# A change to a kernel

A Trainium2 kernel in raw Bass. Each change is traced through the code before it is run; then its result is given, and at the end why.

## The inputs

From the reference program:

~~~python
kernel_name = 'mk_vit_tower_cls_d1_tok_img512_r4_086c2f'
~~~

The reference program's inputs, by name, type and shape:

~~~text
x: float32 [64, 2, 104, 104]
cls_tok: float32 [1, 1, 128]
L0_tok_gamma: float32 [10, 104, 104]
L0_tok_beta: float32 [10, 104, 104]
L0_tok_W: float32 [128, 10, 8, 8]
L0_tok_b: float32 [128]
L0_attn_Wq: float32 [128, 128]
L0_attn_Wk: float32 [128, 128]
L0_attn_Wv: float32 [128, 128]
L0_attn_memory0: float32 [128, 128]
L0_ffn_W: float32 [7, 160, 160]
L0_ffn_b: float32 [7, 160]
~~~

## The kernel

This version passes the check below. Parts that the changes do not touch are left out, as marked.

~~~python
from contextlib import ExitStack
import concourse.bass as bass
from concourse import mybir
F32 = mybir.dt.float32
F32R = mybir.dt.float32r
ALU = mybir.AluOpType
ACT = mybir.ActivationFunctionType
AX = mybir.AxisListType
P = 128
B = 64
E = 128
S = 104
HALF = 4
N = S // (2 * HALF)
PATCHES = N * N
SHIFTS = 5
LR = 0.01
LN_EPS = 1e-5
TOK_EPS = 1e-7
PIXELS = 2 * SHIFTS * S * S
TILES = (PATCHES + 1) // 2
PER_GROUP = 4
# ... lines 23 to 29 stand in the diff
ROW_SLOTS = 4
ROW = (N + N + 1) * B
RING = 2 * N
G_SLOTS = 10
VALUE_SLOTS = 6
STATE_SLOTS = 4
H_SLOTS = 4
H2_SLOTS = 4
OUT_SLOTS = 3
PRODUCTS = 3
TERM_ROWS = PRODUCTS * TOKENS * 2
STAT_CHUNKS = [(0, 28), (28, 24), (52, 12), (64, 16), (80, 12), (92, 12)]
STATS = [(0, 4, "mid", 3), (100, 4, "mid", 3), (0, 4, "edge", 2), (100, 4, "edge", 2),
         (4, 48, "edge", 3), (52, 48, "edge", 3)] + [(4 * q, 4, "mid", 5) for q in range(1, 25)]
WQ, WK, WV, MEM, IDENT, SAME, BIAS, OWN = range(8)
def tokens_of(g):
    return range(TOKENS * g, min(TOKENS * g + TOKENS, PATCHES))
def tiles_of(g):
    return range(PER_GROUP * g, min(PER_GROUP * g + PER_GROUP, TILES))
def pieces(g):
    cuts, out = [tokens_of(g)[0], tokens_of(g)[-1] + 1], []
    cuts[1:1] = [t for t in tokens_of(g)[1:] if t % RING == 0]
    for a, z in zip(cuts, cuts[1:]):
        mid = a + (z - a + 1) // 2 if z - a > 4 else z
        out += [(a, mid - a)] + ([(mid, z - mid)] if mid < z else [])
# ... lines 55 to 78 stand in the diff
        def sb(name, shape, dtype=F32):
            return ctx.enter_context(nc.sbuf_tensor(name, shape, dtype))
        def pb(name):
            return ctx.enter_context(nc.psum_tensor(name, [P, 512], F32))
        def sem(name):
            return ctx.enter_context(nc.semaphore(name))
        images = sb("images", [P, S, S])
        rows = sb("rows", [P, ROW_SLOTS, 2 * N + 1, B])
        gam = sb("gam", [P, SHIFTS, PATCHES])
        bet = sb("bet", [P, SHIFTS, PATCHES])
        wt = sb("wt", [P, SHIFTS, E])
        small = sb("small", [P, 8, E])
        scaled = sb("scaled", [P, SHIFTS, RING, B])
        g_t = sb("g_t", [P, G_SLOTS, COLS])
        g_high = sb("g_high", [P, 2, COLS], F32R)
        g_low = sb("g_low", [P, 2, COLS], F32R)
        values = sb("values", [P, VALUE_SLOTS, 2, E])
        mixed = sb("mixed", [P, VALUE_SLOTS, 2, E])
        state = sb("state", [P, STATE_SLOTS, 2, E])
# ... lines 98 to 106 stand in the diff
        wq_c = sb("wq_c", [P, E])
        wk_c = sb("wk_c", [P, E])
        w_stats = sb("w_stats", [P, 2, 6])
        w_mv = sb("w_mv", [P, 2, 2])
# ... lines 111 to 119 stand in the diff
        cls_col = sb("cls_col", [P, 1])
        cls_t = sb("cls_t", [P, P])
        cls_h = sb("cls_h", [P, E])
        cls_h2 = sb("cls_h2", [P, E])
        cls_result = sb("cls_result", [P, E])
        ln1_stats = sb("ln1_stats", [P, TILES + 1, 6])
        ln1_mv = sb("ln1_mv", [P, TILES + 1, 2])
        ln1_var = sb("ln1_var", [P, TILES + 1])
        rho = sb("rho", [P, TILES + 1])
        ln2_stats = sb("ln2_stats", [P, TILES + 1, 6])
# ... lines 130 to 137 left out
        h2 = [spare[:, (H_SLOTS + i) * width:(H_SLOTS + i + 1) * width] for i in range(H2_SLOTS)]
        result = [spare[:, (H_SLOTS + H2_SLOTS + i) * width:(H_SLOTS + H2_SLOTS + i + 1) * width]
                  for i in range(OUT_SLOTS)]
        conv_ps = [pb("conv0"), pb("conv1")]
        turn_ps = pb("turn")
        vr_ps = pb("vr_ps")
# ... lines 144 to 149 stand in the diff
        weight_in = sem("weight_in")
        beta_in = sem("beta_in")
        first_offsets_in = sem("first_offsets_in")
        row_in = [sem(f"row_in{i}") for i in range(ROW_SLOTS)]
        images_in = [sem(f"images_in{i}") for i in range(len(STAT_CHUNKS))]
        terms_parked = sem("terms_parked")
        terms_in = sem("terms_in")
        mixed_in = [sem(f"mixed_in{i}") for i in range(VALUE_SLOTS)]
        stored = [sem(f"stored{i}") for i in range(OUT_SLOTS)]
        cls_stored = sem("cls_stored")
        consts_ready = sem("consts_ready")
        zeros_ready = sem("zeros_ready")
        cls_padded = sem("cls_padded")
        weight_stats_done = sem("weight_stats_done")
        weight_means_ready = sem("weight_means_ready")
        centered = sem("centered")
        products_done = sem("products_done")
        w_vr_ready = sem("w_vr_ready")
        w_high_ready = sem("w_high_ready")
        w_low_ready = sem("w_low_ready")
        cls_t_ready = sem("cls_t_ready")
# ... lines 171 to 173 left out
        terms_zero = sem("terms_zero")
        stats_step = sem("stats_step")
        sums_ready = sem("sums_ready")
        image_sums_done = sem("image_sums_done")
        image_var_ready = sem("image_var_ready")
        image_power_ready = sem("image_power_ready")
        scale_parts_step = sem("scale_parts_step")
        scale_cols_zero = sem("scale_cols_zero")
        scale_cols_ready = sem("scale_cols_ready")
        scale_rows_done = sem("scale_rows_done")
        own_scales_ready = sem("own_scales_ready")
        scaled_first = sem("scaled_first")
# ... lines 186 to 198 left out
        rho_ready = sem("rho_ready")
        vr_done = sem("vr_done")
        vr_ready = sem("vr_ready")
        state_done = sem("state_done")
        state_ready = sem("state_ready")
        out_done = sem("out_done")
        h2_ready = sem("h2_ready")
        ln2_stats_ready = sem("ln2_stats_ready")
# ... lines 207 to 215 left out
        def wait_scaled(eng, s, a, n):
            last = (a + n - 1) // N
            if a // N == 0:
                eng.wait_ge(scaled_first, s + 1)
            if last > 0:
                eng.wait_ge(scaled_rows, SHIFTS * (last - 1) + s + 1)
        def wait_group(eng, g):
            if g < EARLY:
# ... lines 224 to 226 left out
        def tile_of(buf, slots, t):
            at = (t % PER_GROUP) * E
            return buf[t // PER_GROUP % slots][:, at:at + E]
        def scale_shift(eng, r, s):
            offsets = (r if s < 3 else r - 1) % ROW_SLOTS
            right = N + (s - 1) % 2
            window = rows[:, r % ROW_SLOTS, 0:N] if s == 0 else rows[:, offsets, right:right + N]
            gains = gam[:, s, r * N:r * N + N].unsqueeze(2).to_broadcast([P, N, B])
            at = r % 2 * N
            return eng.tensor_tensor(scaled[:, s, at:at + N], window, gains, ALU.mult)
        block = ctx.enter_context(nc.Block())
        @block.sync
        def _(sp):
            def load_row(r):
                if r >= ROW_SLOTS:
                    sp.wait_ge(scaled_rows, SHIFTS * (r - 3))
                sp.dma_start(rows[:, r % ROW_SLOTS], x_windows[:, r]).then_inc(row_in[r % ROW_SLOTS], 16)
            def load_images(i):
                row, count = STAT_CHUNKS[i]
                sp.dma_start(images[:, row:row + count], x_rows[:, row:row + count]).then_inc(images_in[i], 16)
            def mix(t):
                sp.wait_ge(vr_ready, tile_no(t))
                if t >= 0:
                    sp.dma_start(mixed[0:B, t % VALUE_SLOTS], values[0:B, t % VALUE_SLOTS]).then_inc(
                        mixed_in[t % VALUE_SLOTS], 16)
                if t + 1 < TILES:
                    after = (t + 1) % VALUE_SLOTS
                    sp.dma_start(mixed[B:P, after], values[B:P, t % VALUE_SLOTS]).then_inc(mixed_in[after], 16)
            def store(g):
                sp.wait_ge(result_ready, g + 1)
                count = len(tiles_of(g))
                block_of = result[g % OUT_SLOTS].rearrange("p (k e) -> p k e", e=E)
                for half in range(2 if count > 1 else 1):
# ... lines 260 to 271 stand in the diff
                load_images(i)
# ... lines 273 to 281 stand in the diff
                    next_row += 1
                if 0 <= t + PER_GROUP < TILES:
                    mix(t + PER_GROUP)
                if t % PER_GROUP == 0 and t // PER_GROUP >= 3:
                    g = t // PER_GROUP - 3
                    if g == 0:
                        sp.wait_ge(result_ready, 1)
                        sp.dma_start(out[:, 0], cls_result[B:P]).then_inc(cls_stored, 16)
                    store(g)
            for g in range((TILES + 1) // PER_GROUP - 2, GROUPS):
                store(g)
            for i in range(OUT_SLOTS):
                total = sum(16 * (2 if len(tiles_of(g)) > 1 else 1) for g in range(GROUPS) if g % OUT_SLOTS == i)
                sp.wait_ge(stored[i], total)
            sp.wait_ge(cls_stored, 16)
        @block.tensor
        def _(pe):
            def conv(item):
                g, s, a, n = item
# ... lines 301 to 303 left out
                at, first = (a - tokens_of(g)[0]) * B, s == 0 and a == tokens_of(g)[0]
                last = pe.matmul(conv_ps[g % 2][:, at:at + n * B], wt[:, s], scaled[:, s, a % RING:a % RING + n],
                                 start=first, stop=(g < EARLY and s == SHIFTS - 1), skip_group_check=True)
                if a + n == tokens_of(g)[-1] + 1:
                    last.then_inc(conv_step, 1)
                    if s == SHIFTS - 1 and g >= EARLY:
                        cols = len(tokens_of(g)) * B
                        pe.matmul(conv_ps[g % 2][:, 0:cols], terms[:, g], own_scales[:, 0:cols], start=False, stop=True,
                                  skip_group_check=True).then_inc(group_done, 1)
            def conv_shifts(g, a, z):
                for item in conv_items(g):
                    if a <= item[1] < z:
                        conv(item)
            def late_conv(t, half):
                share = [i for i, st in enumerate(ITEM_STEPS) if st == t]
                mid = (len(share) + 1) // 2
                for i in share[:mid] if half == 0 else share[mid:]:
                    conv(LATE_ITEMS[i])
            def early(g):
                if g > 0:
                    pe.wait_ge(g_whole, g)
                pe.matmul(terms_ps[:, 0:COLS], terms[:, g], own_scales[:], start=True, stop=True).then_inc(early_terms, 1)
            def turn(g):
# ... lines 327 to 329 left out
                for i in range(len(tiles_of(g))):
                    last = pe.transpose(turn_ps[:, i * E:i * E + E], g_t[:, g % G_SLOTS, i * E:i * E + E], small[:, IDENT])
                last.then_inc(turned, 1)
            def vr(t):
                g, at = t // PER_GROUP, (t % PER_GROUP) * E
                pe.wait_ge(low_ready, g + 1)
                pe.wait_ge(vr_ready, tile_no(t) - 1)
                for i, (x, w) in enumerate(((g_low, w_high), (g_high, w_low), (g_high, w_high))):
                    last = pe.matmul(vr_ps[:, 0:2 * E], x[:, g % 2, at:at + E], w[:], start=(i == 0), stop=(i == 2))
                last.then_inc(vr_done, 1)
            def update(t):
                pe.wait_ge(state_ready, tile_no(t) - 1)
                pe.wait_ge(mixed_in[t % VALUE_SLOTS], 32 * (t // VALUE_SLOTS + 1))
                last = pe.matmul(state_ps[:, 0:E], mixed[:, t % VALUE_SLOTS, 0], mixed[:, t % VALUE_SLOTS, 1],
                                 start=False, stop=False, skip_group_check=True)
                if t < TILES - 1:
                    last = pe.matmul(state_ps[:, E:2 * E], values[:, t % VALUE_SLOTS, 0], values[:, t % VALUE_SLOTS, 1],
                                     start=False, stop=False, skip_group_check=True)
                last.then_inc(state_done, 1)
            def read(t):
                pe.wait_ge(state_ready, tile_no(t))
                if t > 0:
                    pe.wait_ge(h2_ready, tile_no(t - 2))
                at = (t % PER_GROUP) * E
                pe.matmul(out_ps[t % 2][:, 0:2 * E], g_t[:, t // PER_GROUP % G_SLOTS, at:at + E],
                          state[:, t % STATE_SLOTS], start=True, stop=True).then_inc(out_done, 1)
            def step(t):
# ... lines 357 to 365 stand in the diff
                    early(g + LEAD + 1)
# ... lines 367 to 372 stand in the diff
            pe.matmul(out_ps[0][:, E:2 * E], center[:], small[:, WV], start=True, stop=True,
# ... lines 374 to 388 stand in the diff
            for blk, ps in enumerate((turn_ps, terms_ps)):
                count = P if blk == 0 else PATCHES - P
                for kind, table in enumerate((bet, gam)):
                    for s in range(SHIFTS):
                        last = pe.matmul(ps[0:count, kind * E:kind * E + E], table[:, s, blk * P:blk * P + count],
                                         wt[:, s], start=(kind == 0 and s == 0), stop=(kind == 1 and s == SHIFTS - 1),
                                         skip_group_check=True)
                    if kind == 0:
# ... lines 397 to 417 stand in the diff
            early(0)
            for t in range(START, TILES):
                step(t)
        @block.scalar
        def _(act):
            def group_out(g):
                cols = len(tokens_of(g)) * B
                if g < EARLY:
                    act.wait_ge(conv_step, SHIFTS * (g + 1))
                else:
                    act.wait_ge(group_done, g - EARLY + 1)
                if g >= G_SLOTS:
                    act.wait_ge(out_done, tile_no(tiles_of(g - G_SLOTS)[-1]))
                act.copy(g_t[:, g % G_SLOTS, 0:cols], conv_ps[g % 2][:, 0:cols]).then_inc(g_ready, 1)
            def high(g):
                wait_group(act, g)
                if g >= 2:
                    act.wait_ge(vr_done, tile_no(tiles_of(g - 2)[-1]))
                cols = len(tiles_of(g)) * E
                act.copy(g_high[:, g % 2, 0:cols], g_t[:, g % G_SLOTS, 0:cols]).then_inc(high_ready, 1)
            def rows_out(g):
                act.wait_ge(turned, g + 1)
                if g >= H_SLOTS:
                    act.wait_ge(h2_ready, tile_no(tiles_of(g - H_SLOTS)[-1]))
                cols = len(tiles_of(g)) * E
                act.activation(h[g % H_SLOTS][:, 0:cols], turn_ps[:, 0:cols], ACT.Identity,
                               scale=moments[:, 4:5]).then_inc(h_ready, 1)
            def values_out(t):
                act.wait_ge(vr_done, tile_no(t))
                act.wait_ge(rho_ready, t // PER_GROUP + 2)
                act.activation(values[:, t % VALUE_SLOTS].rearrange("p a e -> p (a e)"), vr_ps[:, 0:2 * E], ACT.Identity,
                               scale=rho[:, t + 1:t + 2]).then_inc(vr_ready, 1)
            def state_out(t):
                act.wait_ge(state_done, tile_no(t))
                act.copy(state[:, t % STATE_SLOTS].rearrange("p a e -> p (a e)"),
                         state_ps[:, 0:2 * E]).then_inc(state_ready, 1)
            def finish(t):
# ... lines 455 to 458 left out
                last = act.activation(tile_of(result, OUT_SLOTS, t), tile_of(h2, H2_SLOTS, t), ACT.Identity,
                                      scale=ln2_gain[:, t + 1:t + 2], bias=ln2_shift[:, t + 1:t + 2])
                if t == tiles_of(g)[-1]:
                    last.then_inc(result_ready, 1)
            def finish_cls():
                act.wait_ge(ln2_affine_ready, 1)
                act.activation(cls_result[:], cls_h2[:], ACT.Identity, scale=ln2_gain[:, 0:1], bias=ln2_shift[:, 0:1])
            def step(t):
# ... lines 467 to 469 left out
                if i == 0 and g + LEAD < GROUPS:
# ... lines 471 to 475 left out
                if t >= 0 and i == 0 and g + LEAD < GROUPS:
                    rows_out(g + LEAD)
                if i == 1 and g >= 2:
                    for k in tiles_of(g - 2)[:2]:
                        finish(k)
                if i >= 2 and g >= 2:
                    finish(tiles_of(g - 2)[i])
                if t == 2 * PER_GROUP - 1:
                    finish_cls()
# ... lines 485 to 526 stand in the diff
                finish(k)
        @block.vector
        def _(dve):
            def whole(g):
                dve.wait_ge(early_terms, g + 1)
                dve.wait_ge(g_ready, g + 1)
                dve.tensor_tensor(g_t[:, g % G_SLOTS], terms_ps[:, 0:COLS], g_t[:, g % G_SLOTS],
                                  ALU.add).then_inc(g_whole, 1)
            def ln1_stats_of(g, tiles, last=False):
                dve.wait_ge(h_ready, g + 1)
                for t in tiles:
                    op = dve.bn_stats(ln1_stats[:, t + 1], tile_of(h, H_SLOTS, t))
# ... lines 539 to 545 left out
            def ln1_variance(g):
                a, z = tiles_of(g)[0] + 1, tiles_of(g)[-1] + 2
                dve.wait_ge(ln1_mv_ready, g + 2)
                dve.tensor_scalar(ln1_var[:, a:z], ln1_mv[:, a:z, 1], powers[:, 7:8], moments[:, 3:4], ALU.add,
                                  ALU.mult).then_inc(ln1_var_ready, 1)
            def add_out(t):
                dve.wait_ge(out_done, tile_no(t))
                if t % PER_GROUP == 0 and t // PER_GROUP >= H2_SLOTS:
                    dve.wait_ge(result_ready, t // PER_GROUP - H2_SLOTS + 1)
                for half in range(2):
                    a = half * B
                    last = dve.scalar_tensor_tensor(tile_of(h2, H2_SLOTS, t)[a:a + B],
                                                    out_ps[t % 2][a:a + B, half * E:half * E + E], rho[a:a + B, t + 1:t + 2],
                                                    tile_of(h, H_SLOTS, t)[a:a + B], ALU.mult, ALU.add)
                last.then_inc(h2_ready, 1)
# ... lines 561 to 566 stand in the diff
                for c in range(a, z):
                    last = dve.bn_aggr(ln2_mv[:, c], ln2_stats[:, c])
                last.then_inc(ln2_mv_ready, 1)
            def ln2_variance(g):
                a, z = ln2_cols(g)
                dve.wait_ge(ln2_mv_ready, g + 1)
                dve.tensor_scalar(ln2_var[:, a:z], ln2_mv[:, a:z, 1], LN_EPS, None, ALU.add).then_inc(ln2_var_ready, 1)
            def ln2_affine(g):
                a, z = ln2_cols(g)
                dve.wait_ge(ln2_rstd_ready, g + 1)
                dve.tensor_scalar(ln2_gain[:, a:z], ln2_rstd[:, a:z], 1.0, None, ALU.add)
                dve.scalar_tensor_tensor(ln2_shift[:, a:z], ln2_mv[:, a:z, 0], -1.0, ln2_rstd[:, a:z], ALU.mult,
                                         ALU.mult).then_inc(ln2_affine_ready, 1)
            def step(t):
                g, i = t // PER_GROUP, t % PER_GROUP
# ... lines 582 to 587 stand in the diff
                    ln2_stats_of(t - 2)
                if i == 1 and ahead < GROUPS:
                    ln1_stats_of(ahead, tiles_of(ahead)[:3], last=len(tiles_of(ahead)) == 1)
                if i == 1 and g >= 1:
                    ln2_moments(g - 1)
                    ln2_variance(g - 1)
                if i == 2 and ahead < GROUPS:
                    ln1_moments(ahead)
                    ln1_variance(ahead)
                if i == 2 and ahead + 1 < EARLY:
                    whole(ahead + 1)
                if i == 3 and g >= 1:
                    ln2_affine(g - 1)
            dve.memset(zeros[:], 0.0).then_inc(zeros_ready, 1)
            dve.memset(cls_t[:], 0.0).then_inc(cls_padded, 1)
            dve.memset(cls_h[0:B], 0.0)
            dve.memset(cls_h2[0:B], 0.0)
# ... lines 605 to 610 stand in the diff
            dve.tensor_scalar(center[:], small[:, IDENT], -1.0 / E, None, ALU.add).then_inc(centered, 1)
# ... lines 612 to 636 stand in the diff
                    if row <= first + n - 1 < row + count:
                        part = images[:, first:first + n]
                        if cols == "mid":
                            part = part[:, :, HALF:S - HALF]
# ... lines 641 to 693 stand in the diff
            for t in range(START, TILES + 1):
                step(t)
            last = GROUPS - 1
            ln2_stats_of(TILES - 1)
            ln2_moments(last)
            ln2_variance(last)
# ... lines 700 to 702 left out
        def _(pool):
            def scale(r, s):
                if s == 0:
                    pool.wait_ge(row_in[r % ROW_SLOTS], 16 * (r // ROW_SLOTS + 1))
                if r >= 2:
                    pool.wait_ge(conv_step, SHIFTS * last_group_of_row(r - 2) + s + 1)
                scale_shift(pool, r, s).then_inc(scaled_rows, 1)
            def low(g):
                pool.wait_ge(high_ready, g + 1)
                cols = len(tiles_of(g)) * E
                pool.tensor_tensor(g_low[:, g % 2, 0:cols], g_t[:, g % G_SLOTS, 0:cols], g_high[:, g % 2, 0:cols],
                                   ALU.subtract).then_inc(low_ready, 1)
            def ln1_power(g):
                a, z = tiles_of(g)[0] + 1, tiles_of(g)[-1] + 2
                pool.wait_ge(ln1_var_ready, g + 2)
                pool.tensor_tensor(rho[:, a:z], ln1_var[:, a:z], powers[:, 0:z - a], ALU.pow).then_inc(rho_ready, 1)
            def ln2_power(g):
                a, z = ln2_cols(g)
                pool.wait_ge(ln2_var_ready, g + 1)
                pool.tensor_tensor(ln2_rstd[:, a:z], ln2_var[:, a:z], powers[:, 0:z - a],
                                   ALU.pow).then_inc(ln2_rstd_ready, 1)
            def step(t):
                g, i = t // PER_GROUP, t % PER_GROUP
                if i == 0 and g + LEAD < GROUPS:
# ... lines 727 to 729 left out
                if i == 3 and g + LEAD < GROUPS:
                    ln1_power(g + LEAD)
                for r, s, st in LATE_SCALES:
                    if st == t:
                        scale(r, s)
            pool.memset(powers[:, 0:6], -0.5)
            pool.memset(powers[:, 6:7], 0.5).then_inc(consts_ready, 1)
            for a, z in ((0, 2), (2, 4), (4, 6), (6, len(STATS))):
                _, n_rows, cols, w = STATS[a]
                count = n_rows * (S - 2 * HALF if cols == "mid" else 2 * HALF)
                pool.memset(stat_w[:, 0, 2 * a:2 * z], float(w * count // 2))
                last = pool.memset(stat_w[:, 1, 2 * a:2 * z], float(w))
            last.then_inc(consts_ready, 1)
            pool.wait_ge(consts_ready, 3)
            pool.wait_ge(ln1_var_ready, 1)
            pool.tensor_tensor(rho[:, 0:1], ln1_var[:, 0:1], powers[:, 0:1], ALU.pow).then_inc(rho_ready, 1)
            pool.wait_ge(gamma_in, 16)
            for r in range(1, EARLY_ROWS):
                for s in range(SHIFTS):
                    if r == EARLY_ROWS - 1 and s == 2:
                        pool.wait_ge(image_var_ready, 1)
                        pool.tensor_tensor(moments[:, 4:6], moments[:, 3:4].to_broadcast([P, 2]), powers[:, 5:7],
                                           ALU.pow).then_inc(image_power_ready, 1)
                    scale(r, s)
            for t in range(START, TILES + 1):
                step(t)
            ln2_power(GROUPS - 2)
            ln2_power(GROUPS - 1)
def kernel(x, cls_tok, L0_tok_gamma, L0_tok_beta, L0_tok_W, L0_tok_b, L0_attn_Wq, L0_attn_Wk, L0_attn_Wv,
# ... lines 759 to 768 left out
    offsets = np.zeros((P, N + 1, N + 1, B), np.float32)
    for a in range(2):
        for b in range(2):
            q, src = 32 * (2 * a + b), 32 * (2 * (1 - a) + (1 - b))
            offsets[q:q + 32, 1 - a:1 - a + N, 1 - b:1 - b + N] = patches[src:src + 32]
    smalls = np.zeros((P, 8, E), np.float32)
    smalls[:, WQ], smalls[:, WK] = np.asarray(L0_attn_Wq), np.asarray(L0_attn_Wk)
    smalls[:, WV], smalls[:, MEM] = np.asarray(L0_attn_Wv).T, np.asarray(L0_attn_memory0).T
    smalls[:, IDENT] = np.eye(P)
    smalls[:, SAME] = np.kron(np.eye(B), np.ones((2, 1)))[:, list(range(B)) * 2]
    smalls[0, BIAS] = np.asarray(L0_tok_b)
    smalls[0:TERM_ROWS, OWN, 0:TOKENS] = np.tile(np.repeat(np.eye(TOKENS), 2, axis=0), (PRODUCTS, 1))
    arrays = {
# ... lines 782 to 784 left out
        "gamma": windows(gamma.reshape(SHIFTS, 2, S, S)).reshape(P, SHIFTS, PATCHES),
        "beta": windows(beta.reshape(SHIFTS, 2, S, S)).reshape(P, SHIFTS, PATCHES),
        "weight": w.reshape(E, SHIFTS, 2, 2, HALF, 2, HALF).transpose(3, 5, 2, 4, 6, 1, 0).reshape(P, SHIFTS, E),
        "smalls": smalls,
# ... lines 789 to 795 left out
    args.append(nc.dram_tensor("out", (B, PATCHES + 1, E), F32, kind="ExternalOutput").ap())
    args.append(nc.dram_tensor("parked", (PATCHES, 2, 2, E), F32, kind="Internal").ap())
    tower(nc, *args)
    return run_bass_kernel_spmd(nc, [in_map], core_ids=[0]).results[0]["out"]
~~~

## The check

Each version is built for the chip and then run in the instruction-level simulator with its race detector on. The run must end, and the outputs must be finite and agree with the reference within bounds. A version can fail by a data race, a semaphore race, a deadlock, NaN or inf, wrong values, a read of memory that it has not written, or a refusal by the build. The simulator fills memory that was never written with NaN and refuses most reads of bytes that still belong to an earlier tile. The race detector takes semaphore waits and drains, with what follows from them, as order. Queue order serves between TensorE's matmuls and transposes, except in the row-tile case below; on another engine it does not order a compute instruction's write after an earlier compute instruction's read, whatever the distance. It also counts as data races, when nothing orders them, two engines on one PSUM bank and 32-partition quadrant, reads included; two matmuls from different row tiles of one tiling mode into one bank and quadrant; and two Pool instructions in which different Q7 cores both read or both write the same 16 partitions, the cores being counted from each operand's start partition. A wait on an engine's compute instruction covers its earlier compute instructions. Most reads of SBUF or PSUM bytes last written under another tensor's name are refused, padding included.

## Change 1, to the kernel above

~~~diff
--- before.py
+++ after.py
@@ -23,7 +23,8 @@
 GROUPS = (TILES + PER_GROUP - 1) // PER_GROUP
 TOKENS = 2 * PER_GROUP
 COLS = TOKENS * B
-EARLY = 7
+EARLY = 5
+EARLY_SHIFTS = 2
 LEAD = 2
 START = -LEAD * PER_GROUP
 CONV_END = 71
@@ -55,24 +56,25 @@
     return out
 def conv_items(g):
     return [(g, s, a, n) for s in range(SHIFTS) for a, n in pieces(g)]
-LATE_ITEMS = [item for g in range(EARLY, GROUPS) for item in conv_items(g)]
+LATE_ITEMS = [item for g in range(EARLY - 1, GROUPS) for item in conv_items(g) if g >= EARLY or item[1] >= EARLY_SHIFTS]
 LATE_COST = [n for _, _, _, n in LATE_ITEMS]
+FIRST = (6, 3, 2, 1, 1, 1, 1, 1)
 def late_item_step(i):
-    share = sum(LATE_COST[:i]) / sum(LATE_COST)
-    first = 0.14
-    if share < first:
-        return START + int(share / first * -START)
-    return int((share - first) / (1 - first) * CONV_END)
+    if i < sum(FIRST):
+        return START + next(k for k in range(len(FIRST)) if i < sum(FIRST[:k + 1]))
+    return int(sum(LATE_COST[sum(FIRST):i]) / sum(LATE_COST[sum(FIRST):]) * CONV_END)
 ITEM_STEPS = [late_item_step(i) for i in range(len(LATE_ITEMS))]
-GROUP_STEP = {g: max(st for (gi, _, _, _), st in zip(LATE_ITEMS, ITEM_STEPS) if gi == g) for g in range(EARLY, GROUPS)}
+GROUP_STEP = {g: max(st for (gi, _, _, _), st in zip(LATE_ITEMS, ITEM_STEPS) if gi == g) for g in range(EARLY - 1, GROUPS)}
 def last_group_of_row(r):
     return (N * r + N - 1) // TOKENS
+EARLY_ROWS = 4
+FIRST_SCALES = (-7, -5, -4, -3, -2)
 def scale_step(r, s):
+    if r == EARLY_ROWS:
+        return FIRST_SCALES[s]
     g = last_group_of_row(r - 2)
-    if g < EARLY:
-        return START
-    return 1 + max(st for (gi, si, _, _), st in zip(LATE_ITEMS, ITEM_STEPS) if gi == g and si == s)
-EARLY_ROWS = 5
+    steps = [st for (gi, si, _, _), st in zip(LATE_ITEMS, ITEM_STEPS) if gi == g and si == s]
+    return 1 + max(steps)
 LATE_SCALES = [(r, s, scale_step(r, s)) for r in range(EARLY_ROWS, N) for s in range(SHIFTS)]
 def tower(nc, x_rows, x_windows, first_offsets, gamma, beta, weight, smalls, cls_tok, out, parked):
     with ExitStack() as ctx:
@@ -98,9 +100,8 @@
         terms = sb("terms", [P, GROUPS, E], F32R)
         term_parts = sb("term_parts", [P, 2, 2, 2, E], F32R)
         own_scales = sb("own_scales", [P, COLS], F32R)
-        scale_high = sb("scale_high", [P, 2], F32R)
-        scale_low = sb("scale_low", [P, 2])
         scale_cols = sb("scale_cols", [P, P])
+        row_high = sb("row_high", [P, B], F32R)
         zeros = sb("zeros", [P, E])
         ones = sb("ones", [P, E])
         center = sb("center", [P, E])
@@ -111,9 +112,8 @@
         w_vr = sb("w_vr", [P, 2 * E])
         w_high = sb("w_high", [P, 2 * E], F32R)
         w_low = sb("w_low", [P, 2 * E], F32R)
-        stats = sb("stats", [P, 2 * len(STATS), 3])
         stat_w = sb("stat_w", [P, 2, 2 * len(STATS)])
-        stat_tmp = sb("stat_tmp", [P, 3, 2 * len(STATS)])
+        stat_tmp = sb("stat_tmp", [P, 2, 2 * len(STATS)])
         sums = sb("sums", [P, 2])
         moments = sb("moments", [P, 7])
         powers = sb("powers", [P, 8])
@@ -144,6 +144,8 @@
         state_ps = pb("state_ps")
         out_ps = [pb("out0"), pb("out1")]
         terms_ps = pb("terms_ps")
+        stats = out_ps[1][:, 0:6 * len(STATS)].rearrange("p (a b) -> p a b", b=3)
+        weighted = out_ps[1][:, 6 * len(STATS):8 * len(STATS)]
         small_in = sem("small_in")
         cls_in = sem("cls_in")
         gamma_in = sem("gamma_in")
@@ -260,12 +262,13 @@
                     sp.dma_start(out[:, bass.ds(1 + TOKENS * g + half, count, 2)],
                                  block_of[half * B:half * B + B, 0:count]).then_inc(stored[g % OUT_SLOTS], 16)
             sp.dma_start(gam[:], gamma).then_inc(gamma_in, 16)
+            load_row(0)
             sp.dma_start(rows[:, ROW_SLOTS - 1, N:2 * N + 1], first_offsets).then_inc(first_offsets_in, 16)
-            load_row(0)
             sp.dma_start(wt[:], weight).then_inc(weight_in, 16)
-            load_images(0)
+            sp.dma_start(small[:], smalls).then_inc(small_in, 16)
             load_row(1)
             sp.dma_start(bet[:], beta).then_inc(beta_in, 16)
+            load_images(0)
             load_images(1)
             load_row(2)
             for i in range(2, len(STAT_CHUNKS)):
@@ -273,9 +276,15 @@
             sp.wait_ge(scaled_first, SHIFTS)
             load_row(3)
             mix(-1)
-            for r in range(4, EARLY_ROWS):
-                load_row(r)
-            next_row = EARLY_ROWS
+            sp.wait_ge(terms_zero, 1)
+            sp.wait_ge(terms_parked, 32)
+            full = PATCHES // TOKENS
+            for prod, part in enumerate((0, 1, 0)):
+                at, src = prod * 2 * TOKENS, parked[0:full * TOKENS, :, part].rearrange("(g j) k e -> (j k) g e", j=TOKENS)
+                sp.dma_start(terms[at:at + 2 * TOKENS, 0:full].bitcast(F32), src).then_inc(terms_in, 16)
+                sp.dma_start(terms[at:at + 2, full].bitcast(F32), parked[full * TOKENS, :, part]).then_inc(terms_in, 16)
+            load_row(4)
+            next_row = 5
             for t in range(START, TILES + 2):
                 while next_row < N and (next_row - 3 < EARLY_ROWS or scale_step(next_row - 3, SHIFTS - 1) < t):
                     load_row(next_row)
@@ -357,9 +366,12 @@
                 g, i = t // PER_GROUP, t % PER_GROUP
                 if t >= 0:
                     update(t)
+                if t == START:
+                    late_conv(t, 0)
                 if i == 0 and g + LEAD < GROUPS:
                     turn(g + LEAD)
-                late_conv(t, 0)
+                if t > START:
+                    late_conv(t, 0)
                 if 0 <= t + PER_GROUP < TILES:
                     vr(t + PER_GROUP)
                 if i == 1 and g + LEAD + 1 < EARLY:
@@ -367,6 +379,8 @@
                 late_conv(t, 1)
                 if t >= 0:
                     read(t)
+            pe.wait_ge(weight_in, 16)
+            conv_shifts(0, 0, SHIFTS)
             pe.wait_ge(small_in, 16)
             pe.wait_ge(centered, 3)
             pe.matmul(out_ps[0][:, 0:E], wk_c[:], wq_c[:], start=True, stop=True, skip_group_check=True)
@@ -374,15 +388,6 @@
                       skip_group_check=True).then_inc(products_done, 1)
             pe.matmul(state_ps[:, 0:E], wq_c[:], small[:, MEM], start=True, stop=False, skip_group_check=True)
             pe.matmul(state_ps[:, E:2 * E], wq_c[:], small[:, MEM], start=False, stop=False, skip_group_check=True)
-            pe.wait_ge(weight_in, 16)
-            conv_shifts(0, 0, SHIFTS)
-            pe.wait_ge(cls_t_ready, 1)
-            pe.wait_ge(w_vr_ready, 2)
-            pe.matmul(vr_ps[:, 0:2 * E], cls_t[:], w_vr[:], start=True, stop=True).then_inc(vr_done, 1)
-            conv_shifts(1, 0, SHIFTS)
-            pe.wait_ge(vr_ready, 1)
-            pe.matmul(state_ps[:, E:2 * E], values[:, VALUE_SLOTS - 1, 0], values[:, VALUE_SLOTS - 1, 1], start=False,
-                      stop=False, skip_group_check=True).then_inc(state_done, 1)
             pe.wait_ge(gamma_in, 16)
             pe.wait_ge(beta_in, 16)
             pe.wait_ge(consts_ready, 1)
@@ -397,21 +402,26 @@
                         pe.matmul(ps[0:count, 0:E], ones[:, 0:count], small[:, BIAS], start=False, stop=False,
                                   skip_group_check=True)
                 last.then_inc(tables_done, 1)
+            pe.wait_ge(cls_t_ready, 1)
+            pe.wait_ge(w_vr_ready, 2)
+            pe.matmul(vr_ps[:, 0:2 * E], cls_t[:], w_vr[:], start=True, stop=True).then_inc(vr_done, 1)
+            conv_shifts(1, 0, SHIFTS)
+            pe.wait_ge(vr_ready, 1)
+            pe.matmul(state_ps[:, E:2 * E], values[:, VALUE_SLOTS - 1, 0], values[:, VALUE_SLOTS - 1, 1], start=False,
+                      stop=False, skip_group_check=True).then_inc(state_done, 1)
             conv_shifts(2, 0, SHIFTS)
+            conv_shifts(3, 0, 3)
+            pe.wait_ge(sums_ready, 2)
+            pe.matmul(out_ps[0][:, 2 * E:2 * E + 2], small[:, SAME], sums[:], start=True,
+                      stop=True).then_inc(image_sums_done, 1)
+            conv_shifts(3, 3, SHIFTS)
+            pe.wait_ge(scale_cols_ready, 1)
+            pe.matmul(out_ps[0][:, 0:B], scale_cols[:], small[:, IDENT, 0:B], start=True,
+                      stop=True).then_inc(scale_rows_done, 1)
             pe.wait_ge(state_ready, 1)
             pe.matmul(out_ps[1][:, 0:E], cls_t[:], state[:, STATE_SLOTS - 1, 1], start=True,
                       stop=True).then_inc(out_done, 1)
-            for g in range(3, EARLY - 1):
-                conv_shifts(g, 0, SHIFTS)
-            conv_shifts(EARLY - 1, 0, 2)
-            pe.wait_ge(sums_ready, 2)
-            pe.matmul(out_ps[0][:, 2 * E:2 * E + 2], small[:, SAME], sums[:], start=True,
-                      stop=True).then_inc(image_sums_done, 1)
-            conv_shifts(EARLY - 1, 2, 4)
-            pe.wait_ge(scale_cols_ready, 2)
-            pe.matmul(out_ps[0][:, 0:B], scale_cols[:], small[:, IDENT, 0:B], start=True,
-                      stop=True).then_inc(scale_rows_done, 1)
-            conv_shifts(EARLY - 1, 4, SHIFTS)
+            conv_shifts(EARLY - 1, 0, EARLY_SHIFTS)
             pe.wait_ge(own_scales_ready, 1)
             pe.wait_ge(terms_in, 16 * 2 * PRODUCTS)
             pe.wait_ge(table_low_ready, 2)
@@ -485,42 +495,38 @@
                 for done, st in GROUP_STEP.items():
                     if st == t:
                         group_out(done)
-            act.dma_start(small[:], smalls).then_inc(small_in, 16)
             act.dma_start(cls_col[:], cls_tok.rearrange("(e o) -> e o", o=1)).then_inc(cls_in, 16)
             act.dma_start(cls_h[B:P], cls_tok.partition_broadcast(B)).then_inc(cls_in, 16)
             act.wait_ge(zeros_ready, 1)
             act.copy(terms[:], zeros[:].unsqueeze(1).to_broadcast([P, GROUPS, E])).then_inc(terms_zero, 1)
+            act.wait_ge(scale_cols_zero, 1)
+            group_out(0)
             act.wait_ge(products_done, 1)
             act.copy(w_vr[:, 0:E], out_ps[0][:, 0:E]).then_inc(w_vr_ready, 1)
             act.mul(w_vr[:, E:2 * E], out_ps[0][:, E:2 * E], LR).then_inc(w_vr_ready, 1)
             act.wait_ge(w_vr_ready, 2)
             act.copy(w_high[:], w_vr[:]).then_inc(w_high_ready, 1)
-            group_out(0)
-            act.wait_ge(vr_done, 1)
-            act.wait_ge(rho_ready, 1)
-            act.activation(values[:, VALUE_SLOTS - 1].rearrange("p a e -> p (a e)"), vr_ps[:, 0:2 * E], ACT.Identity,
-                           scale=rho[:, 0:1]).then_inc(vr_ready, 1)
-            group_out(1)
-            act.wait_ge(state_done, 1)
-            act.copy(state[:, STATE_SLOTS - 1, 1], state_ps[:, E:2 * E]).then_inc(state_ready, 1)
             for blk, ps in enumerate((turn_ps, terms_ps)):
                 count = P if blk == 0 else PATCHES - P
                 act.wait_ge(tables_done, blk + 1)
                 act.copy(term_parts[0:count, blk, :, 0],
                          ps[0:count, 0:2 * E].rearrange("p (k e) -> p k e", e=E)).then_inc(table_high_ready, 1)
+            act.wait_ge(vr_done, 1)
+            act.wait_ge(rho_ready, 1)
+            act.activation(values[:, VALUE_SLOTS - 1].rearrange("p a e -> p (a e)"), vr_ps[:, 0:2 * E], ACT.Identity,
+                           scale=rho[:, 0:1]).then_inc(vr_ready, 1)
             for blk in range(2):
                 count = P if blk == 0 else PATCHES - P
                 act.wait_ge(table_low_ready, blk + 1)
                 act.dma_start(parked[blk * P:blk * P + count], term_parts[0:count, blk].bitcast(F32)).then_inc(terms_parked, 16)
-            act.wait_ge(terms_zero, 1)
-            act.wait_ge(terms_parked, 32)
-            full = PATCHES // TOKENS
-            for prod, part in enumerate((0, 0, 1)):
-                at, src = prod * 2 * TOKENS, parked[0:full * TOKENS, :, part].rearrange("(g j) k e -> (j k) g e", j=TOKENS)
-                act.dma_start(terms[at:at + 2 * TOKENS, 0:full].bitcast(F32), src).then_inc(terms_in, 16)
-                act.dma_start(terms[at:at + 2, full].bitcast(F32), parked[full * TOKENS, :, part]).then_inc(terms_in, 16)
-            for g in range(2, EARLY):
-                group_out(g)
+            group_out(1)
+            act.wait_ge(state_done, 1)
+            act.copy(state[:, STATE_SLOTS - 1, 1], state_ps[:, E:2 * E]).then_inc(state_ready, 1)
+            group_out(2)
+            act.wait_ge(image_power_ready, 1)
+            act.copy(scale_cols[:, 0:TERM_ROWS].rearrange("p (r k) -> p r k", k=2),
+                     moments[:, 5:7].unsqueeze(1).to_broadcast([P, TERM_ROWS // 2, 2])).then_inc(scale_cols_ready, 1)
+            group_out(3)
             for t in range(START, TILES):
                 step(t)
             for k in range(tiles_of((TILES - 1) // PER_GROUP - 2)[0], TILES):
@@ -561,6 +567,13 @@
             def ln2_stats_of(t):
                 dve.wait_ge(h2_ready, tile_no(t))
                 dve.bn_stats(ln2_stats[:, t + 1], tile_of(h2, H2_SLOTS, t)).then_inc(ln2_stats_ready, 1)
+            def add_cls():
+                dve.wait_ge(out_done, 1)
+                dve.scalar_tensor_tensor(cls_h2[B:P], out_ps[1][B:P, 0:E], rho[B:P, 0:1], cls_h[B:P], ALU.mult,
+                                         ALU.add).then_inc(h2_ready, 1)
+            def cls_stats():
+                dve.wait_ge(h2_ready, 1)
+                dve.bn_stats(ln2_stats[:, 0], cls_h2[:]).then_inc(ln2_stats_ready, 1)
             def ln2_moments(g):
                 a, z = ln2_cols(g)
                 dve.wait_ge(ln2_stats_ready, z)
@@ -582,6 +595,10 @@
                 ahead = g + LEAD
                 if i == 2 and ahead < GROUPS and len(tiles_of(ahead)) > 1:
                     ln1_stats_of(ahead, tiles_of(ahead)[3:], last=True)
+                if t == -3:
+                    add_cls()
+                if t == -2:
+                    cls_stats()
                 if 0 < t <= TILES:
                     add_out(t - 1)
                 if 1 < t <= TILES:
@@ -605,6 +622,12 @@
             dve.memset(scale_cols[:], 0.0).then_inc(scale_cols_zero, 1)
             dve.memset(ones[:], 1.0)
             dve.memset(powers[:, 7:8], LN_EPS).then_inc(consts_ready, 1)
+            dve.wait_ge(gamma_in, 16)
+            dve.wait_ge(row_in[0], 16)
+            for s in range(SHIFTS):
+                if s == 3:
+                    dve.wait_ge(first_offsets_in, 16)
+                scale_shift(dve, 0, s).then_inc(scaled_first, 1)
             dve.wait_ge(small_in, 16)
             for i, w in enumerate((WQ, WK)):
                 dve.bn_stats(w_stats[:, i], small[:, w]).then_inc(weight_stats_done, 1)
@@ -612,25 +635,17 @@
             dve.wait_ge(weight_stats_done, 2)
             for i in range(2):
                 dve.bn_aggr(w_mv[:, i], w_stats[:, i]).then_inc(weight_means_ready, 1)
+            dve.wait_ge(weight_means_ready, 2)
+            for i, (w, dst) in enumerate(((WQ, wq_c), (WK, wk_c))):
+                dve.tensor_scalar(dst[:], small[:, w], w_mv[:, i, 0:1], None, ALU.subtract).then_inc(centered, 1)
             dve.wait_ge(cls_in, 32)
             dve.wait_ge(cls_padded, 1)
             dve.tensor_copy(cls_t[:, B:P], cls_col[:].to_broadcast([P, B])).then_inc(cls_t_ready, 1)
-            dve.wait_ge(weight_means_ready, 2)
-            for i, (w, dst) in enumerate(((WQ, wq_c), (WK, wk_c))):
-                dve.tensor_scalar(dst[:], small[:, w], w_mv[:, i, 0:1], None, ALU.subtract).then_inc(centered, 1)
             dve.bn_stats(ln1_stats[:, 0], cls_h[:]).then_inc(ln1_stats_ready, 1)
             dve.wait_ge(ln1_stats_ready, 1)
             dve.bn_aggr(ln1_mv[:, 0], ln1_stats[:, 0]).then_inc(ln1_mv_ready, 1)
             dve.wait_ge(ln1_mv_ready, 1)
             dve.tensor_scalar(ln1_var[:, 0:1], ln1_mv[:, 0, 1:2], LN_EPS, None, ALU.add).then_inc(ln1_var_ready, 1)
-            dve.wait_ge(gamma_in, 16)
-            dve.wait_ge(row_in[0], 16)
-            for s in range(SHIFTS):
-                if s == 3:
-                    dve.wait_ge(first_offsets_in, 16)
-                scale_shift(dve, 0, s).then_inc(scaled_first, 1)
-            dve.wait_ge(w_high_ready, 1)
-            dve.tensor_tensor(w_low[:], w_vr[:], w_high[:], ALU.subtract).then_inc(w_low_ready, 1)
             for i, (row, count) in enumerate(STAT_CHUNKS):
                 dve.wait_ge(images_in[i], 16)
                 for j, (first, n, cols, _) in enumerate(STATS):
@@ -641,53 +656,45 @@
                         else:
                             part = part.rearrange("p r (g q) -> p r g q", q=HALF)[:, :, 0:S // HALF:S // HALF - 1]
                         last_stats = dve.bn_stats(stats[:, 2 * j:2 * j + 2].rearrange("p a b -> p (a b)"), part)
-                if i == 2:
+                if i == 0:
+                    dve.wait_ge(w_high_ready, 1)
+                    dve.tensor_tensor(w_low[:], w_vr[:], w_high[:], ALU.subtract).then_inc(w_low_ready, 1)
+                if i == 1:
                     for blk, ps in enumerate((turn_ps, terms_ps)):
                         m = P if blk == 0 else PATCHES - P
                         dve.wait_ge(table_high_ready, blk + 1)
                         dve.tensor_tensor(term_parts[0:m, blk, :, 1], ps[0:m, 0:2 * E].rearrange("p (k e) -> p k e", e=E),
                                           term_parts[0:m, blk, :, 0], ALU.subtract).then_inc(table_low_ready, 1)
-                if i == 3:
-                    dve.wait_ge(out_done, 1)
-                    dve.scalar_tensor_tensor(cls_h2[B:P], out_ps[1][B:P, 0:E], rho[B:P, 0:1], cls_h[B:P], ALU.mult,
-                                             ALU.add).then_inc(h2_ready, 1)
             last_stats.then_inc(stats_step, 1)
-            dve.wait_ge(h2_ready, 1)
-            dve.bn_stats(ln2_stats[:, 0], cls_h2[:]).then_inc(ln2_stats_ready, 1)
             dve.wait_ge(stats_step, 1)
             dve.tensor_tensor(stat_tmp[:, 0], stats[:, :, 1], stat_w[:, 0], ALU.mult)
-            dve.tensor_tensor(stat_tmp[:, 2], stats[:, :, 2], stat_w[:, 1], ALU.mult).then_inc(stats_step, 1)
+            dve.tensor_tensor(weighted, stats[:, :, 2], stat_w[:, 1], ALU.mult).then_inc(stats_step, 1)
             dve.wait_ge(stats_step, 2)
             dve.tensor_reduce(sums[:, 0:1], stat_tmp[:, 0], AX.X, ALU.add).then_inc(sums_ready, 1)
-            dve.tensor_tensor(stat_tmp[:, 1], stat_tmp[:, 0], stats[:, :, 1], ALU.mult).then_inc(stats_step, 1)
+            dve.tensor_tensor(stat_tmp[:, 1], stats[:, :, 1], stat_tmp[:, 0], ALU.mult).then_inc(stats_step, 1)
             dve.wait_ge(stats_step, 3)
-            dve.tensor_tensor(stat_tmp[:, 0], stat_tmp[:, 1], stat_tmp[:, 2], ALU.add).then_inc(stats_step, 1)
+            dve.tensor_tensor(stat_tmp[:, 0], weighted, stat_tmp[:, 1], ALU.add).then_inc(stats_step, 1)
             dve.wait_ge(stats_step, 4)
             dve.tensor_reduce(sums[:, 1:2], stat_tmp[:, 0], AX.X, ALU.add).then_inc(sums_ready, 1)
+            both = out_ps[0][:, 2 * E:2 * E + 2]
             dve.wait_ge(image_sums_done, 1)
-            dve.tensor_scalar(moments[:, 0:2], out_ps[0][:, 2 * E:2 * E + 2], 1.0 / PIXELS, None,
-                              ALU.mult).then_inc(stats_step, 1)
+            dve.tensor_scalar(moments[:, 0:1], both[:, 0:1], 1.0 / PIXELS ** 2, None, ALU.mult).then_inc(stats_step, 1)
+            dve.tensor_scalar(moments[:, 6:7], both[:, 0:1], -1.0 / PIXELS, None, ALU.mult).then_inc(stats_step, 1)
             dve.wait_ge(stats_step, 5)
-            dve.tensor_tensor(moments[:, 2:3], moments[:, 0:1], moments[:, 0:1], ALU.mult).then_inc(stats_step, 1)
-            dve.wait_ge(stats_step, 6)
-            dve.scalar_tensor_tensor(moments[:, 3:4], moments[:, 1:2], TOK_EPS, moments[:, 2:3], ALU.add,
+            dve.tensor_scalar(moments[:, 2:3], both[:, 0:1], moments[:, 0:1], TOK_EPS, ALU.mult,
+                              ALU.subtract).then_inc(stats_step, 1)
+            dve.wait_ge(stats_step, 7)
+            dve.scalar_tensor_tensor(moments[:, 3:4], both[:, 1:2], 1.0 / PIXELS, moments[:, 2:3], ALU.mult,
                                      ALU.subtract).then_inc(image_var_ready, 1)
-            dve.tensor_scalar(moments[:, 6:7], moments[:, 0:1], -1.0, None, ALU.mult).then_inc(stats_step, 1)
-            dve.wait_ge(image_power_ready, 1)
-            dve.wait_ge(stats_step, 7)
-            dve.tensor_copy(scale_high[:], moments[:, 5:7]).then_inc(scale_parts_step, 1)
+            scale_rows = out_ps[0][:, 0:B]
+            a, z = 4 * TOKENS, TERM_ROWS
+            dve.wait_ge(scale_rows_done, 1)
+            dve.tensor_copy(row_high[:], scale_rows).then_inc(scale_parts_step, 1)
             dve.wait_ge(scale_parts_step, 1)
-            dve.tensor_tensor(scale_low[:], moments[:, 5:7], scale_high[:], ALU.subtract).then_inc(scale_parts_step, 1)
-            by_row = scale_cols[:, 0:TERM_ROWS].rearrange("p (q j k) -> p q j k", q=PRODUCTS, k=2)
-            dve.wait_ge(scale_cols_zero, 1)
-            for first in (0, 2):
-                dve.tensor_copy(by_row[:, first], scale_high[:].unsqueeze(1).to_broadcast([P, TOKENS, 2]))
+            dve.tensor_tensor(scale_rows[a:z], scale_rows[a:z], row_high[a:z], ALU.subtract).then_inc(scale_parts_step, 1)
             dve.wait_ge(scale_parts_step, 2)
-            dve.tensor_copy(by_row[:, 1], scale_low[:].unsqueeze(1).to_broadcast([P, TOKENS, 2])).then_inc(
-                scale_cols_ready, 2)
-            dve.wait_ge(scale_rows_done, 1)
             dve.tensor_tensor(own_scales[:].rearrange("p (j b) -> p j b", b=B),
-                              out_ps[0][:, 0:B].unsqueeze(1).to_broadcast([P, TOKENS, B]),
+                              scale_rows.unsqueeze(1).to_broadcast([P, TOKENS, B]),
                               small[:, OWN, 0:TOKENS].unsqueeze(2).to_broadcast([P, TOKENS, B]),
                               ALU.mult).then_inc(own_scales_ready, 1)
             whole(0)
~~~

### Trace

1. Hunks in order.
 - Constants: `EARLY` 7→5, `EARLY_SHIFTS = 2`, `FIRST`, `EARLY_ROWS` 5→4, `FIRST_SCALES`, new step tables.
 - Buffers: `scale_high`, `scale_low`, `stats` leave SBUF. `row_high` [P,64] F32R arrives. `stat_tmp` has 2 rows. `stats` and `weighted` become views of `out_ps[1]`.
 - Sync queue: DMA order changes; the `small` load and the `terms` loads move here.
 - TensorE: `late_conv` precedes `turn` at START; the prologue is reordered, with tables before the cls `vr` matmul.
 - ScalarE: prologue reordered, table copies before the `rho_ready` wait; it now writes `scale_cols`.
 - VectorE: `add_cls` and `cls_stats` move into steps -3 and -2; row 0 scaling moves up; the moment chain and `own_scales` are rewritten.

2. Schedule tables. N=13, PATCHES=169, TILES=85, GROUPS=22, START=-8. Group 4 covers tokens 32..39 in pieces (32,4),(36,4). `LATE_ITEMS` opens with (4,s) for s=2,3,4, six items, all at step -8. Group 5 has ten items, spread 3,2,1,1,1,1,1 over -7..-1, so `sum(FIRST)`=16 ends exactly there. Group 6 starts at step 0. Middle: group 13 ends near step 37, while `high(13)` is at step 44. Group 20 ends near 70 and `high(20)` is at 72. Each group is ready in time.

3. Row ring. Row 4 overwrites row 2; `scale(4,s)` waits `conv_step` ≥ 20+s+1. s=0,1 come from `conv_shifts(EARLY - 1, 0, EARLY_SHIFTS)`, s=2..4 from step -8. Group 6's piece (52,4) waits `scaled_rows` ≥ 15+s+1, met by Pool steps -7..-2. `load_row(6)` waits 15, which is row 3 complete, needing group 3's convolutions but nothing later on the sync queue. No cycle arises here.

4. Does the prologue deadlock? TensorE: conv(0), products, tables, cls vr, conv(1), wait `vr_ready`, conv(2), conv(3,0..2), `sums_ready`. ScalarE: group_out(0), w_vr, table copies, values, parked DMAs, group_out(1). VectorE: w_low after chunk 0, table lows after chunk 1, then the sums. Pool stops at (3,2) for `image_var_ready`, having done (3,0) and (3,1), which need `conv_step` 16 and 17. Each wait looks back to work already issued, so no cycle appears.

5. `out_ps[1]` sharing. Stats take columns 0..179 and `weighted` 180..239, inside one 512-column bank. TensorE's cls matmul into that bank follows `scale_cols_ready`, hence `image_power_ready`, `image_var_ready` and the last `sums_ready`; VectorE is finished with the stats by then. The Trainium skill's PSUM page allows VectorE only one PSUM tensor input. `stats*stat_w`, `stats*stat_tmp`, `weighted+stat_tmp` and `both` with `moments` each have one. That placement closes.

6. Arithmetic. moments 2 = S·S/PIXELS² − eps and moments 3 = Q/PIXELS − moments 2, the former variance plus eps. `stats_step` runs 1..4, then 5 (column 0), 6 (column 6), 7 (column 2); the waits for 5 and 7 match. `scale_cols` gets 48 columns. Terms parts (0,1,0) pair with scales high, high, low; the low rows are 32..47 = `4 * TOKENS`..`TERM_ROWS`. `own_scales` rounds rows 0..31 on its F32R write. Values agree.

7. cls path. `add_cls` at -3 waits `out_done` 1 and raises `h2_ready` to 1 before add_out(0) at step 1. `read(1)` waits on `h2_ready` before reusing `out_ps[1]`. Ordered.

8. Moved waits: what used to order Pool constants with their readers? `stat_w` is written by Pool: `last = pool.memset(stat_w[:, 1, 2 * a:2 * z], float(w))` and `last.then_inc(consts_ready, 1)`. VectorE reads it in `dve.tensor_tensor(stat_tmp[:, 0], stats[:, :, 1], stat_w[:, 0], ALU.mult)` with no wait on `consts_ready` of its own. In the former order, VectorE waited `table_high_ready` at chunk 2 and `out_done` at chunk 3. Both came after ScalarE's `act.wait_ge(rho_ready, 1)`, and Pool raises `rho_ready` only after `pool.wait_ge(consts_ready, 3)`. That indirect chain ordered the read.

9. Does a chain survive? The `out_done` wait has moved to step -3, after the stats. VectorE's remaining waits before the read are `gamma_in`, `row_in[0]`, `first_offsets_in`, `small_in`, `cls_in`, its own counters, `images_in`, `w_high_ready` and `table_high_ready`. `w_high_ready` follows `products_done`, which rests on DMA and VectorE work. `table_high_ready` now precedes ScalarE's `rho_ready` wait, and rests on `tables_done`. TensorE before `tables_done` waits for `weight_in`, `scaled_first`, `small_in`, `centered`, `gamma_in`, `beta_in` and `consts_ready` 1. Conv(0) touches only row 0, so no Pool counter enters. The image DMAs are issued before any wait on the sync queue.

10. Can `pe.wait_ge(consts_ready, 1)` carry Pool's memsets? `consts_ready` gets one increment from VectorE (powers column 7) and two from Pool. VectorE's precedes `centered`, so the value 1 is already met without Pool; in any case the final `stat_w` increment need not have come. Formerly this wait stood after `vr_ready` 1, so all three were behind it; now Pool's two increments are unordered with it. The `ones` data it guards stays safe through `centered`, but a strict semaphore check might object to the mixed increments.

11. `stat_w` is therefore written by Pool and read by VectorE with no wait path between them. Pool will in practice be long finished, so values would be right. The detector counts waits, not elapsed time.

12. Remaining places: `terms` loads wait `terms_zero` and `terms_parked` 32 on the sync queue; `scale_cols` on ScalarE waits `scale_cols_zero`; moments column 6 reaches ScalarE through `image_var_ready` and `image_power_ready`. These close. The forecast is a data race on `stat_w` between Pool's memsets and VectorE's two weighting multiplies, present on every schedule as a missing order; the mixed `consts_ready` wait is the second possibility.

Verdict before the run: it fails with a data race (chance of passing: 14 in 100).

### Result

The version failed with a data race.

~~~text
RaceCondition: Single-core race (core 0)
READ(stat_w) without proper synchronization with prior op WRITE(stat_w) which is Pool instruction #7, but this READ is only synchronized with Pool instructions through #4.
Prior Instruction I-4014 :  PL Memset out=[dt.float32@stat_w_set:[[120, 128], [1, 4]]] mode=Const constant=1141899264 
Current Instruction I-3029 : DVE TensorTensor wait:S[stats_step]>=1 out=[dt.float32@stat_tmp_set:[[120, 128], [1, 60]]] in=[dt.float32@out1_set+1:[[512, 128], [3, 60]], dt.float32@stat_w_set:[[120, 128], [1, 60]]] op=AluOpType.mult 
~~~

## Trying a fix

Steps 8, 9 and 11 found it: the DVE `stat_w` read, waiting `stats_step` >= 1, is covered through Pool #4, not memset #7 (1141899264 is 576.0). Step 10's wait at count 1 should be 3: that restores the chain through `tables_done` and `table_high_ready`, which a separate VectorE wait would not mend.

~~~diff
--- before.py
+++ after.py
@@ -391,5 +391,5 @@
             pe.wait_ge(gamma_in, 16)
             pe.wait_ge(beta_in, 16)
-            pe.wait_ge(consts_ready, 1)
+            pe.wait_ge(consts_ready, 3)
             for blk, ps in enumerate((turn_ps, terms_ps)):
                 count = P if blk == 0 else PATCHES - P
~~~

Count 3 takes VectorE's one increment and both of Pool's, so every `stat_w` memset precedes `tables_done`, ScalarE's copies and VectorE's `table_high_ready` wait at chunk 1, ahead of both multiplies. It also leaves no uncounted increment. Pool issues its two before any wait, so no cycle arises and no space is used. The main risk is a later fault, in the moved prologue or the late convolution schedule, that the first race hid. Chance of passing: 80 in 100.

The patched version passed the check.

The pass confirms that the new order closes the `stat_w` race and that the check finds no further fault; the patched version was not run on a chip. It cures the fault. It gives up an overlap: the table matmuls, which read nothing of Pool's, now also wait for its memsets. The words "which a separate VectorE wait would not mend" are wrong for the reported race: by the check's rule, a `dve.wait_ge(consts_ready, 3)` ahead of the first multiply would order both reads after every `stat_w` memset. Such a wait would only leave TensorE's wait at count 1, with its mixed increments, as it was. No run tested that version. The cover stays indirect, in TensorE's wait.

## Why change 1 failed

The deciding rule comes from the check: between engines only semaphore waits and drains, with what follows from them, give order. Before the change, ScalarE's `act.wait_ge(rho_ready, 1)` stood ahead of its table copies, and Pool raises `rho_ready` behind `pool.wait_ge(consts_ready, 3)`; VectorE's waits inherited that. The change puts ScalarE's table copies ahead of its `rho_ready` wait and moves VectorE's `out_done` wait behind the multiplies, so no wait before the multiplies carries the order any more.

On a chip the engines run in parallel and meet only through semaphores, as the Trainium skill's architecture page says, so unsynchronised access is a real hazard. Pool likely finishes long before, but nothing guarantees it; not run.

The trace in hindsight. The forecast was right. Steps 8 and 9 decided it: step 8 found the old order, and step 9 listed VectorE's remaining waits and found none that follows Pool.

Step 10's second doubt, the mixed `consts_ready` increments before `pe.wait_ge(consts_ready, 1)`, is not reported by the message. By rule, an increment that a wait does not count is safe when ordered after the wait or after the counted increments; Pool's two are ordered after neither, but here VectorE's precedes `centered`, so the value 1 is already met without Pool. The patched version waits for all three, so the doubt is gone, untested on its own. Steps 2 and 7 rest partly on left-out lines: the step of `high` and the body of `tile_no`. Step 11's "in practice be long finished" is an estimate.

To carry over. When a change reorders prologue work or moves a wait on one engine, check each constant that another engine writes and trace which chain of waits ordered its reader before. Where a constants semaphore is raised by two engines, check which increments can meet the awaited value.
